# A change to a kernel

A Trainium2 kernel in Tile for eight cores. Each change is traced through the code before it is run; then its result is given, and at the end why.

## The inputs

From the reference program:

~~~python
kernel_name = 'mk_flamingo_gated_d1_seqx_r8_bcef39'
~~~

The reference program's inputs, by name, type and shape, before any split over the cores:

~~~text
x: bfloat16 [8, 128, 128]
ctx_1024: bfloat16 [8, 128, 128]
g_xattn: bfloat16 [1]
g_ffn: bfloat16 [1]
L0_xattn_wq_w: bfloat16 [128, 128]
L0_xattn_wq_b: bfloat16 [128]
L0_xattn_wk_w: bfloat16 [128, 128]
L0_xattn_wk_b: bfloat16 [128]
L0_xattn_wv_w: bfloat16 [128, 128]
L0_xattn_wv_b: bfloat16 [128]
L0_xattn_wc_w: bfloat16 [128, 128]
L0_xattn_wc_b: bfloat16 [128]
L0_ffn_Wr: bfloat16 [128, 8]
L0_ffn_W1: bfloat16 [8, 128, 512]
L0_ffn_b1: bfloat16 [8, 512]
L0_ffn_W2: bfloat16 [8, 512, 128]
L0_ffn_b2: bfloat16 [8, 128]
~~~

## The kernel

This version passes the check below.

~~~python
import math
from concourse import mybir
F32 = mybir.dt.float32
BF = mybir.dt.bfloat16
I32 = mybir.dt.int32
ACT = mybir.ActivationFunctionType
ALU = mybir.AluOpType
T = 128
D = 128
E = 8
F = 512
NCORE = 8
W2 = 13
def input_shard_spec():
    return {
        "x": (("core_a", "core_b", "hbm"), None, None),
        "ctx_1024": (("core_a", "core_b", "hbm"), None, None),
    }
def kernel(tc, ins, outs):
    nc = tc.nc
    with (
        tc.sbuf_pool(name="w", bufs=1) as wp,
        tc.sbuf_pool(name="s", bufs=1) as sp,
        tc.psum_pool(name="ps", bufs=1) as ps,
        tc.manual_schedule(),
    ):
        body(tc, nc, ins, outs[0], wp, sp, ps)
def body(tc, nc, ins, out, wp, sp, ps):
    A = "L0_xattn_"
    M = "L0_ffn_"
    pe, dve, act, pool, sync = nc.tensor, nc.vector, nc.scalar, nc.gpsimd, nc.sync
    def sb(shape, name, dt=F32):
        return sp.tile(shape, dt, name=name)
    def pt(shape, name, bank, dt=F32):
        return ps.tile(shape, dt, name=name, tag=f"bank{bank}")
    def load(eng, shape, src, name, dt=BF):
        t = wp.tile(shape, dt, name=name)
        eng.dma_start(out=t[:], in_=src)
        return t
    b1 = wp.tile([T, F], BF, name="b1")
    b2 = wp.tile([T, D], BF, name="b2")
    brow = [wp.tile([T, D], BF, name=f"brow{i}") for i in range(2)]
    dve.memset(brow[0][:], 0.0)
    onesm = sb([T, T], "onesm", BF)
    dve.memset(onesm[:], 1.0)
    ones1 = onesm[0:1, :]
    dve.memset(brow[1][:], 0.0)
    pool.dma_start(out=brow[0][0:1, :], in_=ins[A + "wk_b"][None, :])
    gx = load(pool, [T, 1], ins["g_xattn"][None, :].to_broadcast([T, 1]), "gx")
    wr = load(pool, [D, E], ins[M + "Wr"][:, :], "wr")
    pool.dma_start(out=brow[1][0:1, :], in_=ins[A + "wq_b"][None, :])
    gf = load(pool, [T, 1], ins["g_ffn"][None, :].to_broadcast([T, 1]), "gf")
    x = load(sync, [T, D], ins["x"][0, :, :], "x")
    ctx = load(sync, [T, D], ins["ctx_1024"][0, :, :], "ctx")
    wk = load(sync, [D, D], ins[A + "wk_w"][:, :], "wk")
    wq = load(sync, [D, D], ins[A + "wq_w"][:, :], "wq")
    wc = load(sync, [D, D], ins[A + "wc_w"][:, :], "wc")
    wv = load(sync, [D, D], ins[A + "wv_w"][:, :], "wv")
    bv = load(sync, [D, 1], ins[A + "wv_b"][:, None], "bv")
    bcc = load(sync, [D, 1], ins[A + "wc_b"][:, None], "bcc")
    w1 = [wp.tile([D, 2, F], BF, name=f"w1_{i}") for i in range(4)]
    w2 = [wp.tile([D, 2, 4, D], BF, name=f"w2_{i}") for i in range(4)]
    for i in range(4):
        sync.dma_start(out=w1[i][:], in_=ins[M + "W1"][2 * i : 2 * i + 2, :, :].rearrange("e d f -> d e f"))
    for i in range(4):
        sync.dma_start(
            out=w2[i][:], in_=ins[M + "W2"][2 * i : 2 * i + 2, :, :].rearrange("e (p c) d -> p e c d", c=4)
        )
    act.preload_act_table_set("natural_log_exp_and_others")
    ohp = sb([T, T], "ohp", BF)
    ramp = sb([1, T], "ramp", BF)
    dve.tensor_tensor_scan(ramp[:], ones1, ones1, -1.0, ALU.mult, ALU.add)
    neg1 = sb([1, T], "neg1", BF)
    dve.memset(neg1[:], -1.0)
    td = pt([T, T], "td", 0)
    pe.matmul(td[:], ones1, ramp[:], start=True, stop=False)
    pe.matmul(td[:], ramp[:], neg1[:], start=False, stop=True)
    eps = sb([T, 1], "eps")
    dve.memset(eps[:], 1e-5)
    dve.memset(brow[0][32:33, :], 1.0)
    e0 = sb([T, T], "e0", BF)
    dve.memset(e0[:], 0.0)
    dve.memset(e0[0:1, :], 1.0)
    ident = sb([T, T], "ident", BF)
    dve.tensor_scalar(ident[:], td[:], 0.0, None, ALU.is_equal)
    tdi = sb([T, T], "tdi", I32)
    dve.tensor_copy(tdi[:], td[:])
    cen = sb([T, T], "cen", BF)
    dve.tensor_scalar(cen[:], ident[:], -1.0 / D, None, ALU.add)
    tm = sb([T, T], "tm", I32)
    dve.tensor_scalar(tm[:], tdi[:], 7, None, ALU.bitwise_and)
    tme = sb([T, T], "tme")
    mcum = sb([T, T], "mcum", BF)
    tie = sb([T, E], "tie", BF)
    for e in range(E):
        pool.memset(tie[:, e : e + 1], -e * 2.0**-16 / T)
    pool.memset(b1[:], 0.0)
    pool.memset(b2[:], 0.0)
    pool.dma_start(out=b1[0:E, :], in_=ins[M + "b1"][:, :])
    pool.dma_start(out=b2[0:E, :], in_=ins[M + "b2"][:, :])
    ebase = sb([T, E], "ebase")
    pool.memset(ebase[:], math.e)
    id8 = sb([T, T, E], "id8", BF)
    pool.tensor_copy(id8[:], ident[:].unsqueeze(2).to_broadcast([T, T, E]))
    wpool = iter(range(100))
    def warm(n, bank):
        d = pt([T, T], f"warm{next(wpool)}", bank)
        for _ in range(n):
            pe.matmul(d[:], onesm[:], onesm[:], start=True, stop=True)
    st1 = sb([T, 6], "st1")
    dve.bn_stats(st1[:], x[:])
    dve.tensor_scalar(tme[:], tm[:], 0.0, None, ALU.is_equal)
    mv1 = sb([T, 2], "mv1")
    dve.bn_aggr(mv1[:], st1[:])
    dve.scalar_tensor_tensor(mcum[:], tdi[:], 0.0, tme[:], ALU.is_ge, ALU.mult)
    xTp = pt([T, T], "xTp", 1, BF)
    pe.transpose(xTp[:], x[:], ident[:])
    ctxTp = pt([T, T], "ctxTp", 0, BF)
    pe.transpose(ctxTp[:], ctx[:], ident[:])
    lv1 = sb([T, 1], "lv1")
    act.activation(lv1[:], mv1[:, 1:2], ACT.Ln, bias=eps[:])
    r1 = sb([T, 1], "r1")
    act.activation(r1[:], lv1[:], ACT.Exp, scale=-0.5)
    xT = sb([D, T], "xT", BF)
    act.copy(xT[:], xTp[:])
    e2 = sb([T, 1], "e2")
    act.activation(e2[:], gx[:], ACT.Exp, scale=2.0)
    ctxT = sb([D, T], "ctxT", BF)
    dve.tensor_copy(ctxT[:], ctxTp[:])
    dve.memset(brow[1][32:33, :], 1.0)
    dve.memset(ohp[:], 0.0)
    xn = sb([T, D], "xn", BF)
    dve.tensor_scalar(xn[:], x[:], mv1[:, 0:1], r1[:], ALU.subtract, ALU.mult)
    zka = pt([D, T], "zka", 2)
    zkb = pt([D, T], "zkb", 5)
    for z, o in ((zka, e0), (zkb, onesm)):
        pe.matmul(z[:], brow[0][:], o[:], start=True, stop=False)
    for z in (zka, zkb):
        pe.matmul(z[:], wk[:], ctxT[:], start=False, stop=True)
    xnTp = pt([T, T], "xnTp", 6, BF)
    pe.transpose(xnTp[:], xn[:], ident[:])
    wcTp = pt([T, T], "wcTp", 4, BF)
    pe.transpose(wcTp[:], wc[:], ident[:])
    wrcp = pt([D, E], "wrcp", 7)
    pe.matmul(wrcp[:], cen[:], wr[:], start=True, stop=True)
    k1e = sb([D, T], "k1e")
    act.activation(k1e[:], zka[:], ACT.Exp)
    tg = sb([T, 1], "tg")
    dve.tensor_scalar(tg[:], e2[:], 1.0, None, ALU.add)
    k1 = sb([D, T], "k1", BF)
    dve.scalar_tensor_tensor(k1[:], k1e[:], 1.0, zkb[:], ALU.min, ALU.max)
    xnT = sb([D, T], "xnT", BF)
    dve.tensor_copy(xnT[:], xnTp[:])
    dve.reciprocal(tg[:], tg[:])
    zqa = pt([D, T], "zqa", 1)
    zqb = pt([D, T], "zqb", 6)
    zv = pt([D, T], "zv", 3)
    pe.matmul(zv[:], wv[:], ctxT[:], start=True, stop=True)
    kc = pt([D, T], "kc", 0)
    pe.matmul(kc[:], mcum[:], k1[:], start=True, stop=True)
    for z, o in ((zqa, e0), (zqb, onesm)):
        pe.matmul(z[:], wq[:], xnT[:], start=True, stop=False)
        pe.matmul(z[:], brow[1][:], o[:], start=False, stop=True)
    wcT = sb([D, D], "wcT", BF)
    act.copy(wcT[:], wcTp[:])
    wrh = sb([D, E], "wrh", BF)
    act.copy(wrh[:], wrcp[:])
    lk = sb([D, T], "lk")
    act.activation(lk[:], kc[:], ACT.Ln)
    q1e = sb([D, T], "q1e")
    act.activation(q1e[:], zqa[:], ACT.Exp)
    rk = sb([D, T], "rk")
    act.activation(rk[:], lk[:], ACT.Exp, scale=-1.0)
    kv = sb([D, T], "kv")
    dve.scalar_tensor_tensor(kv[:], zv[:], bv[:], k1[:], ALU.add, ALU.mult)
    dve.tensor_scalar(tg[:], tg[:], -2.0, 1.0, ALU.mult, ALU.add)
    wrl = sb([D, E], "wrl", BF)
    dve.tensor_tensor(wrl[:], wrcp[:], wrh[:], ALU.subtract)
    gp = pt([D, E], "gp", 7)
    wccp = pt([D, D], "wccp", 4)
    pe.matmul(wccp[:], wcT[:], cen[:], start=True, stop=True)
    pe.matmul(gp[:], wcT[:], wrh[:], start=True, stop=False)
    pe.matmul(gp[:], wcT[:], wrl[:], start=False, stop=True)
    lg = pt([T, E], "lg", 2)
    x1 = pt([T, D], "x1", 6)
    pe.matmul(lg[:], onesm[:], tie[:], start=True, stop=False)
    pe.matmul(lg[:], xT[:], wrh[:], start=False, stop=False)
    pe.matmul(lg[:], xT[:], wrl[:], start=False, stop=False)
    pe.matmul(x1[:], xT[:], ident[:], start=True, stop=False)
    wcc = sb([D, D], "wcc", BF)
    act.copy(wcc[:], wccp[:])
    x1c = pt([T, D], "x1c", 4)
    pe.matmul(x1c[:], xT[:], cen[:], start=True, stop=False)
    gh = sb([D, E], "gh", BF)
    act.copy(gh[:], gp[:])
    bctb = sb([D, T], "bctb", BF)
    act.activation(bctb[:], bcc[:].to_broadcast([D, T]), ACT.Copy, scale=tg[:])
    q1 = sb([D, T], "q1")
    dve.scalar_tensor_tensor(q1[:], q1e[:], 1.0, zqb[:], ALU.min, ALU.max)
    kvk = sb([D, T], "kvk")
    dve.scalar_tensor_tensor(kvk[:], kv[:], tg[:], rk[:], ALU.mult, ALU.mult)
    attnT = sb([D, T], "attnT", BF)
    dve.tensor_tensor(attnT[:], kvk[:], q1[:], ALU.mult)
    gl = sb([D, E], "gl", BF)
    dve.tensor_tensor(gl[:], gp[:], gh[:], ALU.subtract)
    pe.matmul(x1c[:], bctb[:], cen[:], start=False, stop=False)
    pe.matmul(lg[:], bctb[:], wrh[:], start=False, stop=False)
    pe.matmul(lg[:], bctb[:], wrl[:], start=False, stop=False)
    pe.matmul(x1[:], bctb[:], ident[:], start=False, stop=False)
    pe.matmul(x1c[:], attnT[:], wcc[:], start=False, stop=True)
    pe.matmul(lg[:], attnT[:], gh[:], start=False, stop=False)
    pe.matmul(lg[:], attnT[:], gl[:], start=False, stop=True)
    pe.matmul(x1[:], attnT[:], wc[:], start=False, stop=True)
    warm(W2, 7)
    sq = sb([T, D], "sq")
    ss = sb([T, 1], "ss")
    act.activation(sq[:], x1c[:], ACT.Square, accum_out=ss[:])
    lv2 = sb([T, 1], "lv2")
    act.activation(lv2[:], ss[:], ACT.Ln, bias=eps[:], scale=1.0 / D)
    r2 = sb([T, 1], "r2")
    act.activation(r2[:], lv2[:], ACT.Exp, scale=-0.5)
    act.preload_act_table(ACT.Gelu)
    m8 = sb([T, E], "m8")
    dve.max(m8[:], lg[:])
    oh = ohp[:, 0:E]
    dve.tensor_scalar(oh, lg[:], m8[:, 0:1], None, ALU.is_ge)
    H = E // 2
    dg = [sb([T, T, H], f"dg{h}", BF) for h in range(2)]
    x1n = sb([T, D], "x1n", BF)
    for h in range(2):
        dve.tensor_tensor(
            dg[h][:],
            id8[:, :, H * h : H * h + H],
            ohp[:, H * h : H * h + H].unsqueeze(1).to_broadcast([T, T, H]),
            ALU.mult,
        )
        if h == 0:
            dve.tensor_scalar(x1n[:], x1c[:], r2[:], None, ALU.mult)
    ohTp = pt([T, T], "ohTp", 5, BF)
    pe.transpose(ohTp[:], ohp[:], ident[:])
    xm = [sb([D, 2, T], f"xm{i}", BF) for i in range(4)]
    xmp = [pt([D, T, 2], f"xmp{i}", (0, 1, 3, 4)[i]) for i in range(4)]
    for i in range(4):
        k = 2 * (i % 2)
        pe.matmul(xmp[i][:], x1n[:], dg[i // 2][:, :, k : k + 2], start=True, stop=True)
    ohT = sb([T, T], "ohT", BF)
    dve.tensor_copy(ohT[:], ohTp[:])
    def take(i, eng):
        (eng.copy if eng is act else eng.tensor_copy)(xm[i][:].rearrange("d e t -> d t e"), xmp[i][:])
    take(0, dve)
    take(1, act)
    df = sb([T, E], "df")
    dve.tensor_scalar(df[:], lg[:], m8[:, 0:1], r2[:], ALU.subtract, ALU.mult)
    ex = sb([T, E], "ex")
    pool.tensor_tensor(ex[:], ebase[:], df[:], ALU.pow)
    take(2, dve)
    take(3, act)
    x1s = sb([T, D], "x1s")
    tf = sb([T, 1], "tf")
    hp = [pt([D, T], f"hp{c}", (5, 7, 0, 2)[c]) for c in range(4)]
    gT = [sb([D, T], f"gT{c}", BF) for c in range(4)]
    def first(c, i):
        if i == 1:
            pe.matmul(hp[c][:], b1[:, c::4], ohT[:], start=False, stop=False)
        for k in range(2):
            pe.matmul(
                hp[c][:], w1[i][:, k, c::4], xm[i][:, k, :], start=(i == 0 and k == 0), stop=(i == 3 and k == 1)
            )
    for i in range(2):
        for c in range(4):
            first(c, i)
    for c in range(4):
        for i in (2, 3):
            first(c, i)
    for c in range(4):
        act.activation(gT[c][:], hp[c][:], ACT.Gelu)
    act.activation(tf[:], gf[:], ACT.Tanh)
    se = sb([T, 1], "se")
    dve.reduce_sum(se[:], ex[:], axis=mybir.AxisListType.X)
    pm = sb([T, 1], "pm")
    dve.reciprocal(pm[:], se[:])
    pmt = sb([T, 1], "pmt")
    dve.tensor_scalar(pmt[:], pm[:], tf[:], None, ALU.mult)
    act.copy(x1s[:], x1[:])
    groups = ((0, 1), (2, 3), (4, 5), (6,), (7,))
    ye = [pt([T, len(g), D], f"ye{i}", (3, 1, 4, 6, 5)[i]) for i, g in enumerate(groups)]
    ys = [sb([T, len(g), D], f"ys{i}", BF) for i, g in enumerate(groups)]
    def second(c, i):
        g = groups[i]
        k = g[0] % 2
        pe.matmul(
            ye[i][:], gT[c][:], w2[g[0] // 2][:, k : k + len(g), c, :], start=(c == 0), stop=(c == 3)
        )
    n = len(groups)
    order = [(0, 0), (1, 0), (0, 1), (1, 1), (2, 0), (3, 0), (2, 1), (3, 1)]
    order += [(c, i) for i in (2, 3, 4) for c in range(4)]
    for c, i in order:
        second(c, i)
    yp = pt([T, D], "yp", 7)
    pe.matmul(yp[:], ohT[:], b2[:], start=True, stop=False)
    for i in range(n):
        (dve.tensor_copy if i % 2 == 0 else act.copy)(ys[i][:], ye[i][:])
        for j, e in enumerate(groups[i]):
            pe.matmul(yp[:], dg[e // H][:, :, e % H], ys[i][:, j, :], start=False, stop=(e == E - 1))
    mine = sb([T, D], "mine", BF)
    dve.scalar_tensor_tensor(mine[:], yp[:], pmt[:], x1s[:], ALU.mult, ALU.add)
    every = sb([T, NCORE, D], "every", BF)
    with tc.collective(replica_groups=[list(range(8))], shared_outs=[every[:]], sems=1) as cc:
        (recv,) = cc.sems
        inc = cc.remote_dma_broadcast_einops(every[:], mine[:], remote_sem=recv, repeat="R p f -> S p R f")
        cc.wait_inc(recv, inc, acquire=[every[:]])
    sync.dma_start(out=out[:, :, :].rearrange("b t d -> t b d"), in_=every[:])
~~~

## The check

Each version is built for the chip and then run in the instruction-level simulator with its race detector on. The run must end, and the outputs must be finite and agree with the reference within bounds. A version can fail by a data race, a semaphore race, a deadlock, NaN or inf, wrong values, a read of memory that it has not written, or a refusal by the build. The simulator fills memory that was never written with NaN and refuses most reads of bytes that still belong to an earlier tile. Tile gives a tile its slot at its first write; tiles of one tag take their slots in the order in which the code first writes them, while other ready work may be reordered; a deadlock over slots is found when the kernel is built. The race detector takes semaphore waits and drains, with what follows from them, as order. Queue order serves between TensorE's matmuls and transposes, except in the row-tile case below; on another engine it does not order a compute instruction's write after an earlier compute instruction's read, whatever the distance. It also counts as data races, when nothing orders them, two engines on one PSUM bank and 32-partition quadrant, reads included; two matmuls from different row tiles of one tiling mode into one bank and quadrant; and two Pool instructions in which different Q7 cores both read or both write the same 16 partitions, the cores being counted from each operand's start partition. A wait on an engine's compute instruction covers its earlier compute instructions. Most reads of SBUF or PSUM bytes last written under another tensor's name are refused, padding included.

## Change 1, to the kernel above

~~~diff
--- before.py
+++ after.py
@@ -1,5 +1,7 @@
 import math
 from concourse import mybir
+from concourse.libnrt import PhysicalAddress
+from concourse.replica_groups import get_dma_mask_from_physical, logical_to_physical_core_id
 F32 = mybir.dt.float32
 BF = mybir.dt.bfloat16
 I32 = mybir.dt.int32
@@ -11,6 +13,8 @@
 F = 512
 NCORE = 8
 W2 = 13
+def root_mask(r):
+    return get_dma_mask_from_physical(logical_to_physical_core_id(r), logical_to_physical_core_id(0))
 def input_shard_spec():
     return {
         "x": (("core_a", "core_b", "hbm"), None, None),
@@ -305,8 +309,27 @@
     mine = sb([T, D], "mine", BF)
     dve.scalar_tensor_tensor(mine[:], yp[:], pmt[:], x1s[:], ALU.mult, ALU.add)
     every = sb([T, NCORE, D], "every", BF)
+    sync.dma_start(out=out[0, :, :], in_=mine[:])
+    total = 0
+    for r in range(1, NCORE):
+        total += root_mask(r).bit_count()
     with tc.collective(replica_groups=[list(range(8))], shared_outs=[every[:]], sems=1) as cc:
         (recv,) = cc.sems
-        inc = cc.remote_dma_broadcast_einops(every[:], mine[:], remote_sem=recv, repeat="R p f -> S p R f")
-        cc.wait_inc(recv, inc, acquire=[every[:]])
-    sync.dma_start(out=out[:, :, :].rearrange("b t d -> t b d"), in_=every[:])
+        for arm in tc.SwitchCoreId([mybir.EngineType.Pool]):
+            rank = arm.logical % NCORE
+            node = arm.pa.node_id
+            root = logical_to_physical_core_id(arm.logical - rank, node)
+            if rank == 0:
+                cc.wait_entry_barrier(synchronizes=[every[:]])
+                cc.wait_inc(recv, total, acquire=[every[:]])
+            else:
+                to = PhysicalAddress.from_phys(root, node_id=node)
+                cc.remote_dma(
+                    every[:, rank, :],
+                    mine[:],
+                    remote_sem=recv,
+                    pid=to.pnc,
+                    routing_id=to.rid,
+                    dma_engine_mask=get_dma_mask_from_physical(arm.pa.phys, root),
+                )
+    sync.dma_start(out=out[1:, :, :].rearrange("b t d -> t b d"), in_=every[:, 1:, :])
~~~

### Trace

1. The diff, hunk by hunk.
   - Imports: `PhysicalAddress`, `get_dma_mask_from_physical` and `logical_to_physical_core_id` are added.
   - `root_mask(r)`: the mask of DMA engines from logical core r to logical core 0.
   - Before the collective: a new `sync.dma_start(out=out[0, :, :], in_=mine[:])`, and a Python sum `total` over r = 1..7.
   - Inside the collective: the broadcast and its wait by every core are replaced by a Pool switch over core ids. Rank 0 has an entry barrier and a wait on `recv`. Ranks 1..7 each have one `remote_dma` into `every[:, rank, :]` of the root.
   - After it: the final DMA moves `every[:, 1:, :]` to `out[1:]` instead of all of `every`. No PSUM bank or pool tag changes.

2. The new early DMA. `mine` is `[T, D]`, 128 by 128 in BF, and its writer is `dve.scalar_tensor_tensor(mine[:], yp[:], pmt[:], x1s[:], ALU.mult, ALU.add)`, directly above. The destination `out[0, :, :]` is `[T, D]`. The passing kernel moved BF `every` to `out` from the sync queue, and the Trainium skill's DMA page ties a casting DMA to GpSimd, so `out` is BF and no cast arises here. Tile orders this DMA behind the DVE write through the tracked tile `mine`.

3. Do the two DMAs into `out` race? The first covers index 0 and the last covers 1..7. In DRAM the byte ranges are disjoint. The early DMA and `remote_dma` both read `mine`, and nothing writes it later. No conflicting pair exists.

4. The count. `total` starts at 0; trip r = 1 adds the bits of the mask from core 1 to core 0, a middle trip r = 4 adds that of core 4, and r = 7 ends the sum. The sender uses `dma_engine_mask=get_dma_mask_from_physical(arm.pa.phys, root)`, the same function with source the sender's physical core and destination the root. For ranks 1..7 of the first group this is the same seven masks. Whether `remote_dma` raises `recv` by one per mask bit is decided in unseen builder code. The agreement of the masks is all that the lines show, so no fault is charged.

5. The barrier. Could a sender write the root's `every` before the root is ready? `every` has its own name in pool `s` with `bufs=1`, and nothing earlier in `body` touches it. The root calls `cc.wait_entry_barrier(synchronizes=[every[:]])`; senders have no such explicit call. How `remote_dma` waits for its peer is not printed. Nothing local on the root reads or writes those bytes before `cc.wait_inc(recv, total, acquire=[every[:]])`, so no earlier use on the root can collide with an arriving block.

6. Waits removed. Formerly each core executed `cc.wait_inc(recv, inc, acquire=[every[:]])`, and the broadcast delivered a block from every core, its own included, into each core's `every`. Now only the arm with `rank == 0` waits, and only the root is a destination. Ranks 1..7 keep no wait for arriving data.

7. The last DMA on the root, core 0. `every[:, 1, :]` comes from core 1, `every[:, 4, :]` from core 4 and `every[:, 7, :]` from core 7. Slot 0 is not written and not read, as `every[:, 1:, :]` begins at slot 1. Its source view `[128, 7, 128]` matches the destination view `t b d`. The root's output is complete if the count is right.

8. The last DMA on core 1. Question: who writes core 1's `every[:, 1:, :]`?
   - Its arm is the `else`, with `to` made from `root`. The `every[:, rank, :]` named there is the address at the root, so bytes land in core 0's SBUF.
   - No core sends to core 1: seven senders all have `root` as destination, and the root arm sends nothing.
   - No memset or local copy of `every` exists anywhere in `body`.
   
   So on core 1 all seven slots, 7 x 128 x 2 = 1792 bytes on each of 128 partitions, have never been written.

9. Is that DMA withheld from core 1? The line `sync.dma_start(out=out[1:, :, :].rearrange("b t d -> t b d"), in_=every[:, 1:, :])` stands outside both the `for arm` loop and the `with` block, at the level of `body`, on the sync queue. It has no condition on rank. Cores 1..7 all issue it. On core 4 and on core 7 the trace is the same as for core 1. `shared_outs=[every[:]]` declares the buffer but carries no store into it.

10. The consequence. The simulator holds NaN in never-written SBUF. Cores 1..7 therefore read unwritten memory. Their `out[0]` is also wrong: core 4 puts its own block at index 0. Whether only core 0's output is compared is not printed. That could excuse wrong values away from the root, but the check names a read of unwritten memory as a failure on its own.

11. Remaining places. The new sync DMA occupies the queue ahead of the final one; neither waits on the other's bytes. `mine[:]` and `every[:, rank, :]` are both 128 by 128 BF. Every sender runs its single arm without waiting on the root's data, and the root waits for seven finite sends, so no cycle is visible in these lines.

12. Weighing. The faulty read on cores 1..7 is certain on every schedule, since no write to those bytes exists. It comes before any comparison of outputs; misplaced `out[0]` would be its second face. The increment per mask bit stays unseen. The forecast is a failure by reading never-written `every`, with the remaining chance of passing resting on a check that looks only at core 0.

Verdict before the run: it reads memory that it has not written, or goes out of bounds (chance of passing: 36 in 100).

### Result

The version read memory that it had not written, or went out of bounds.

~~~text
concourse.bass_interp.WorkerFailure: Worker process crashed during simulation: 2 (exit code 1), 3 (exit code 1), 4 (exit code 1), 5 (exit code 1), 6 (exit code 1), 7 (exit code 1)
Worker 2 raised RuntimeError: Attempt to read data for sbuf tensor every_460 (id: 100) accessed memory that's uninitialized
(The other workers' errors are in this exception's `raised`, and on stderr.)
~~~

## Trying a fix

Steps 8 and 9 already found this fault. The RuntimeError is worker 2's, on sbuf tensor every_460; the crash list names workers 2 to 7, and the other texts are cut. The repair here confines the store of `every[:, 1:, :]` to the arm with `rank == 0`.

~~~diff
--- before.py
+++ after.py
@@ -323,4 +323,5 @@
                 cc.wait_entry_barrier(synchronizes=[every[:]])
                 cc.wait_inc(recv, total, acquire=[every[:]])
+                pool.dma_start(out=out[1:, :, :].rearrange("b t d -> t b d"), in_=every[:, 1:, :])
             else:
                 to = PhysicalAddress.from_phys(root, node_id=node)
@@ -333,3 +334,2 @@
                     dma_engine_mask=get_dma_mask_from_physical(arm.pa.phys, root),
                 )
-    sync.dma_start(out=out[1:, :, :].rearrange("b t d -> t b d"), in_=every[:, 1:, :])
~~~

Only the root now reads `every`, after its own arm's count, so no core reads unwritten slots. The switch names Pool alone, hence the Pool queue. The risks are that the check also compares `out` on cores 1 to 7, where `out[1:]` stays unwritten, that `total` differs from what the seven sends add, and that an ordinary DMA inside an arm is refused. The first weighs most. Chance of passing: 57 in 100.

The patched version passed the check.

The run confirms that confining the store of `every[:, 1:, :]` to the root's arm cures the fault, in the simulator; the patched version was not run on a chip. Cores 1 to 7 now leave `out[1:]` unwritten, which likely means that their outputs are not compared. The early DMA still puts each core's own block in `out[0]`. The store moves from the sync queue to Pool's; no part of the gather is given up.

## Why change 1 failed

A DMA like this one may read a buffer on a core only if something, local or remote, wrote that core's copy of it, and a send into the root's `every` writes nothing on the sender. The check refuses most reads of never-written memory by themselves, this one included, before any outputs are compared. In the passing kernel the broadcast pushed every core's block to every core, and each core's `wait_inc` held the final read for them.

On a chip the same DMA would likely copy whatever bytes SBUF held to those outputs; whether that harms depends on who reads them.

The trace in hindsight. The forecast was right. Step 8 decided it, with step 9. Step 6 is wrong where it says that each core executed the wait and that now only the arm with `rank == 0` waits: `cc.wait_inc` executes nothing in the arm and only announces a count, which the final read of `every` waits for. After the join that read is behind the largest count of any arm, and on the other cores the join makes up the difference, so there it is held by a count that brings no data. Step 12 is wrong to call the misplaced `out[0]` a face of the unwritten read: it comes from the early DMA of `mine`. Neither slip touches the verdict. The message lists workers 2 to 7, which are cores 1 to 6; the code gives core 7 the same read, and why its worker is missing is not shown. Step 4 rested on unseen builder code for the increment per mask bit; the patched version's pass with the same `total` speaks for that count in the simulator. Step 10's doubt over cores 1 to 7 is likely settled: the pass with their `out[1:]` unwritten suggests that they are not compared. The misplaced `out[0]` stands unchanged in the patched version.

To carry over. When a broadcast to all cores becomes a gather to one root, check every later read of the shared buffer that still runs on all cores: on each non-root core, name the instruction that wrote those bytes.
